# A change to a kernel

A Trainium2 kernel in Tile for eight cores. Each change is traced through the code before it is run; then its result is given, and at the end why.

## The reference

~~~python
import numpy as np
import jax
import jax.numpy as jnp
def _softmax(x, axis=-1):
    return jax.nn.softmax(x, axis=axis)
def _gelu(x):
    return jax.nn.gelu(x, approximate=True)
def _silu(x):
    return jax.nn.silu(x)
def _sigmoid(x):
    return jax.nn.sigmoid(x)
def _layernorm(x, axis=-1, eps=1e-05):
    m = jnp.mean(x, axis=axis, keepdims=True)
    v = jnp.var(x, axis=axis, keepdims=True)
    return (x - m) / jnp.sqrt(v + eps)
def _scatter_add(tgt, idx, src, axis=0):
    return tgt.at[idx].add(src)
def _segment_sum(src, seg, n):
    return jax.ops.segment_sum(src, seg, n)
kernel_name = 'mk_adaln_d1_jaxref_r8_ed8d82'
def setup_float32(seed: int=0):
    np.random.seed(seed)
    _w = jnp.asarray
    def _L0_attn_setup():
        import math
        import jax, jax.numpy as jnp
        import numpy as np
        B, T, E, H = (2, 256, 256, 16)
        D = E // H
        def _alibi_slopes(n):
            start = 2.0 ** (-2.0 ** (-(math.log2(n) - 3)))
            return np.array([start * start ** i for i in range(n)], dtype=np.float32)
        key = jax.random.key(0)
        ks = jax.random.split(key, 5)
        w_scale = 0.02
        return {'x': jax.random.normal(ks[0], (B, T, E), dtype=jnp.float32), 'Wq': jax.random.normal(ks[1], (E, E), dtype=jnp.float32) * w_scale, 'bq': jnp.zeros((E,), jnp.float32), 'Wk': jax.random.normal(ks[2], (E, E), dtype=jnp.float32) * w_scale, 'bk': jnp.zeros((E,), jnp.float32), 'Wv': jax.random.normal(ks[3], (E, E), dtype=jnp.float32) * w_scale, 'bv': jnp.zeros((E,), jnp.float32), 'Wo': jax.random.normal(ks[4], (E, E), dtype=jnp.float32) * w_scale, 'bo': jnp.zeros((E,), jnp.float32), 'slopes': jnp.asarray(_alibi_slopes(H))}
    _L0_attn_in = _L0_attn_setup()
    def _L0_ffn_setup():
        import jax, jax.numpy as jnp
        import numpy as np
        TOP_K = 4
        NUM_EXPERTS = 16
        key = jax.random.key(0)
        ks = jax.random.split(key, 6)
        B, S, H, I, E = (2, 128, 256, 224, NUM_EXPERTS)
        return {'x': jax.random.normal(ks[0], (B, S, H), dtype=jnp.float32), 'router_w': jax.random.normal(ks[1], (E, H), dtype=jnp.float32) * 0.02, 'expert_bias': jnp.zeros((E,), dtype=jnp.float32), 'gate_proj': jax.random.normal(ks[2], (E, H, I), dtype=jnp.float32) * 0.02, 'up_proj': jax.random.normal(ks[3], (E, H, I), dtype=jnp.float32) * 0.02, 'down_proj': jax.random.normal(ks[4], (E, I, H), dtype=jnp.float32) * 0.02}
    _L0_ffn_in = _L0_ffn_setup()
    _L0_c = _w((lambda *s: np.random.randn(*s).astype(np.float32) * 0.05)(1, 256))
    _L0_wmod = _w((lambda *s: np.random.randn(*s).astype(np.float32) * 0.05)(256, 6 * 256) * 256 ** (-0.5))
    _d = {'L0_attn_x': _L0_attn_in['x'], 'L0_attn_Wq': _L0_attn_in['Wq'], 'L0_attn_bq': _L0_attn_in['bq'], 'L0_attn_Wk': _L0_attn_in['Wk'], 'L0_attn_bk': _L0_attn_in['bk'], 'L0_attn_Wv': _L0_attn_in['Wv'], 'L0_attn_bv': _L0_attn_in['bv'], 'L0_attn_Wo': _L0_attn_in['Wo'], 'L0_attn_bo': _L0_attn_in['bo'], 'L0_attn_slopes': _L0_attn_in['slopes'], 'L0_ffn_router_w': _L0_ffn_in['router_w'], 'L0_ffn_expert_bias': _L0_ffn_in['expert_bias'], 'L0_ffn_gate_proj': _L0_ffn_in['gate_proj'], 'L0_ffn_up_proj': _L0_ffn_in['up_proj'], 'L0_ffn_down_proj': _L0_ffn_in['down_proj'], 'L0_c': _L0_c, 'L0_wmod': _L0_wmod}
    _x0 = _d['L0_attn_x']
    _d['L0_attn_x'] = jax.random.normal(jax.random.fold_in(jax.random.key(0), 1), (1, 1024, 256), dtype=_x0.dtype)
    del _x0
    return _d
def reference_float32(L0_attn_x, L0_attn_Wq, L0_attn_bq, L0_attn_Wk, L0_attn_bk, L0_attn_Wv, L0_attn_bv, L0_attn_Wo, L0_attn_bo, L0_attn_slopes, L0_ffn_router_w, L0_ffn_expert_bias, L0_ffn_gate_proj, L0_ffn_up_proj, L0_ffn_down_proj, L0_c, L0_wmod):
    def _L0_attn_ref(x, Wq, bq, Wk, bk, Wv, bv, Wo, bo, slopes):
        import math
        import jax, jax.numpy as jnp
        import numpy as np
        B, T, E, H = (2, 256, 256, 16)
        D = E // H
        def _alibi_slopes(n):
            start = 2.0 ** (-2.0 ** (-(math.log2(n) - 3)))
            return np.array([start * start ** i for i in range(n)], dtype=np.float32)
        b, t, e = x.shape
        h, d = (H, e // H)
        scaling = d ** (-0.5)
        q = (jnp.einsum('bte,fe->btf', x, Wq) + bq) * scaling
        k = jnp.einsum('bte,fe->btf', x, Wk) + bk
        v = jnp.einsum('bte,fe->btf', x, Wv) + bv
        q = q.reshape(b, t, h, d)
        k = k.reshape(b, t, h, d)
        v = v.reshape(b, t, h, d)
        scores = jnp.einsum('bihd,bjhd->bhij', q, k)
        pos = jnp.arange(t)
        alibi = -jnp.abs(pos[None, :] - pos[:, None]).astype(scores.dtype)
        scores = scores + slopes[:, None, None] * alibi
        probs = jax.nn.softmax(scores.astype(jnp.float32), axis=-1).astype(scores.dtype)
        out = jnp.einsum('bhij,bjhd->bihd', probs, v).reshape(b, t, e)
        return jnp.einsum('bte,fe->btf', out, Wo) + bo
    def _L0_ffn_ref(x, router_w, expert_bias, gate_proj, up_proj, down_proj):
        import jax, jax.numpy as jnp
        import numpy as np
        TOP_K = 4
        NUM_EXPERTS = 16
        logits = jnp.einsum('bsh,eh->bse', x, router_w) + expert_bias
        scores = jax.nn.softmax(logits, axis=-1)
        top_w, top_idx = jax.lax.top_k(scores, TOP_K)
        top_w = top_w / jnp.sum(top_w, axis=-1, keepdims=True)
        g = jnp.einsum('bsh,khe->bske', x, gate_proj)
        u = jnp.einsum('bsh,khe->bske', x, up_proj)
        act = jax.nn.silu(g) * u
        out = jnp.einsum('bske,keh->bskh', act, down_proj)
        sel = jnp.take_along_axis(out, top_idx[..., None], axis=2)
        return jnp.sum(sel * top_w[..., None], axis=2)
    x = L0_attn_x
    mod = (_silu(L0_c) @ L0_wmod).reshape(L0_c.shape[0], 6, 1, -1)
    sa, ca, ga, sb, cb, gb = (mod[:, 0], mod[:, 1], mod[:, 2], mod[:, 3], mod[:, 4], mod[:, 5])
    ga = (2 * (ga >= 0) - 1) * jnp.maximum(jnp.abs(ga), 0.25)
    gb = (2 * (gb >= 0) - 1) * jnp.maximum(jnp.abs(gb), 0.25)
    h = _layernorm(x, axis=-1) * (1 + ca) + sa
    x = x + ga * _L0_attn_ref(h, L0_attn_Wq, L0_attn_bq, L0_attn_Wk, L0_attn_bk, L0_attn_Wv, L0_attn_bv, L0_attn_Wo, L0_attn_bo, L0_attn_slopes)
    h = _layernorm(x, axis=-1) * (1 + cb) + sb
    x = x + gb * _L0_ffn_ref(h, L0_ffn_router_w, L0_ffn_expert_bias, L0_ffn_gate_proj, L0_ffn_up_proj, L0_ffn_down_proj)
    return x
_drawn_inputs = setup_float32
def setup_float32(seed=0):
    import zlib
    import numpy as np
    out = dict(_drawn_inputs(seed))
    spreads = {'L0_attn_bq': (0.0, 0.8),
     'L0_attn_bk': (0.0, 0.8),
     'L0_attn_bv': (0.0, 0.8),
     'L0_attn_bo': (0.0, 0.331),
     'L0_ffn_expert_bias': (0.0, 0.8)}
    factors = {'L0_attn_Wq': 8.0,
     'L0_attn_Wk': 8.0,
     'L0_attn_Wv': 8.0,
     'L0_attn_Wo': 6.051,
     'L0_attn_slopes': 8.0,
     'L0_ffn_router_w': 8.0,
     'L0_ffn_gate_proj': 8.0,
     'L0_ffn_up_proj': 8.0,
     'L0_ffn_down_proj': 8.0}
    for name, (base, spread) in spreads.items():
        noise = np.random.default_rng([zlib.crc32(name.encode()), seed]).standard_normal(out[name].shape)
        drawn = base * np.exp(spread * noise) if base else spread * noise
        out[name] = jnp.asarray(drawn.astype(out[name].dtype))
    for name, factor in factors.items():
        out[name] = (out[name] * factor).astype(out[name].dtype)
    return out
def setup_inputs():
    return {k: jnp.asarray(v).astype(jnp.bfloat16) for k, v in setup_float32(0).items()}
def reference(**inputs):
    out = reference_float32(**{k: v.astype(jnp.float32) for k, v in inputs.items()})
    return jax.tree.map(lambda v: v.astype(jnp.bfloat16), out)
~~~

## The kernel

This version passes the check below.

~~~python
import contextlib
import numpy as np
import concourse.bass as bass
from concourse import mybir
from concourse.replica_groups import get_cc_xor_peer_info
BF = mybir.dt.bfloat16
F32 = mybir.dt.float32
HF = mybir.dt.float16
ACT = mybir.ActivationFunctionType
ALU = mybir.AluOpType
SHIFT = 48.0
def input_shard_spec():
    return {}
def _tables():
    p = np.arange(128)
    ident = np.eye(128, dtype=np.float32)
    negabs = -np.abs(p[:, None] - p[None, :]).astype(np.float32)
    d = p % 32
    mq = np.zeros((128, 128), np.float32)
    mq[d < 16] = 1.0
    mq[d == 16] = -4.0 * np.arange(128)
    mq[(d == 17) | (d == 18)] = 4.0
    mq[d == 19] = -4.0 * SHIFT
    gm = np.zeros((128, 128), np.float32)
    cs = np.zeros((128, 4), np.float32)
    for h in range(16):
        gm[h, (h % 4) * 32:(h % 4) * 32 + 32] = 1.0
        cs[h, h // 4] = 1.0
    cst = np.concatenate([ident, gm, cs, negabs, mq], axis=1).astype(np.float16)
    mk = np.zeros((8, 128, 8, 128), np.float32)
    lo = np.arange(128, dtype=np.float32)
    for pid in range(8):
        for k in range(8):
            jb = (pid + k) % 8
            s = float(np.sign(pid - jb))
            mk[pid, d < 16, k, :] = 1.0
            mk[pid, d == 16, k, :] = s
            mk[pid, d == 17, k, :] = s * (jb - pid) * 128.0
            mk[pid, d == 18, k, :] = s * lo
            mk[pid, d == 19, k, :] = 1.0
    return cst, mk.reshape(8 * 128, 1024).astype(np.float16)
def kernel(tc, ins, outs):
    nc = tc.nc
    out = outs[0]
    V, S, G, T = nc.vector, nc.scalar, nc.gpsimd, nc.tensor
    x = ins["L0_attn_x"]
    cst_np, mk_np = _tables()
    cst_d = nc.inline_tensor(cst_np, name="cst_tab")
    mk_d = nc.inline_tensor(mk_np, name="mk_tab")
    es = contextlib.ExitStack()
    sb = es.enter_context(tc.sbuf_pool(name="sb", bufs=1))
    pp = es.enter_context(tc.psum_pool(name="pp", bufs=1))
    Sb = [pp.tile([128, 2, 512], F32, name=f"S{i}") for i in range(2)]
    Ob = pp.tile([128, 512], F32, name="O")
    Pj = [pp.tile([128, 512], F32, name=f"J{i}") for i in range(2)]
    Tb = pp.tile([128, 512], F32, name="Tr")
    rot = {"j": 0, "s": 0, "p": 0}
    def nxt(key, lst):
        rot[key] += 1
        return lst[rot[key] % len(lst)]
    def trv(dt):
        return Tb[:].bitcast(dt)
    def st(shape, dt, name):
        return sb.tile(shape, dt, name=name)
    xt = [st([128, 256], BF, f"xt{k}") for k in range(8)]
    ccol = st([128, 2], BF, "ccol")
    wm = st([128, 2, 1536], BF, "wm")
    cst = st([128, 516], HF, "cst")
    mk = st([128, 1024], HF, "mk")
    wqn = st([128, 2, 256], BF, "wqn")
    wkn = st([128, 2, 256], BF, "wkn")
    wvn = st([128, 2, 256], BF, "wvn")
    won = st([128, 2, 256], BF, "won")
    gk = st([16, 2, 32], BF, "gk")
    slbc = st([128, 16], BF, "slbc")
    ebbc = st([128, 16], BF, "ebbc")
    bvc = st([128, 2], BF, "bvc")
    boc = st([128, 2], BF, "boc")
    rwn = st([16, 256], BF, "rwn")
    wgu = st([128, 16, 2, 2, 224], BF, "wgu")
    wdn = st([128, 28, 256], BF, "wdn")
    junk = st([128, 512], HF, "junk")
    es.enter_context(tc.manual_schedule(engines={mybir.EngineType.PE, mybir.EngineType.Activation,
                                                 mybir.EngineType.DVE, mybir.EngineType.SP,
                                                 mybir.EngineType.Pool}))
    S.preload_act_table_set("natural_log_exp_and_others")
    V.memset(gk[:], 0.0)
    V.memset(gk[:, 0, 17:20], 1.0)
    V.memset(gk[:, 1, 16:20], 1.0)
    V.memset(junk[:], 0.0)
    WkT = st([128, 2, 16, 32], BF, "WkT")
    WqT = st([128, 2, 16, 32], BF, "WqT")
    QBD = st([128, 4, 4, 128], HF, "QBD")
    Va = st([128, 8, 16, 17], HF, "Va")
    eps = st([128, 1], F32, "eps")
    V.memset(eps[:], 1e-5)
    V.memset(WkT[:], 0.0)
    V.memset(WqT[:], 0.0)
    V.memset(QBD[:], 0.0)
    V.memset(Va[:, :, :, 16:17], 1.0)
    nc.sync.dma_start(out=ccol[:], in_=ins["L0_c"][0, :].rearrange("(p k) -> p k", k=2))
    wm_d = ins["L0_wmod"][:, :].rearrange("(p k) f -> p k f", k=2)
    def wn(ap):
        return ap.rearrange("(m p) e -> p m e", p=128)
    nc.scalar.dma_start(out=cst[:], in_=cst_d[:, :])
    nc.scalar.dma_start(out=wkn[:], in_=wn(ins["L0_attn_Wk"][:, :]))
    nc.scalar.dma_start(out=wm[:, :, 0:512], in_=wm_d[:, :, 0:512])
    pid_s = nc.sync.partition_id()
    def ldx(k):
        off = ((pid_s + k) % 8) * 128
        nc.sync.dma_start(out=xt[k][:], in_=x[0, bass.ds(off, 128), :])
    ldx(0)
    ldx(1)
    nc.scalar.dma_start(out=wqn[:], in_=wn(ins["L0_attn_Wq"][:, :]))
    nc.scalar.dma_start(out=wvn[:], in_=wn(ins["L0_attn_Wv"][:, :]))
    nc.sync.dma_start(out=mk[:], in_=mk_d[bass.ds(pid_s * 128, 128), :])
    for k in range(2, 4):
        ldx(k)
    for k in range(4, 8):
        ldx(k)
    nc.sync.dma_start(out=wm[:, :, 512:1536], in_=wm_d[:, :, 512:1536])
    nc.sync.dma_start(out=won[:], in_=wn(ins["L0_attn_Wo"][:, :]))
    nc.sync.dma_start(out=rwn[:], in_=ins["L0_ffn_router_w"][:, :])
    with nc.allow_non_contiguous_dma("small bias vectors"):
        sl = ins["L0_attn_slopes"][:]
        G.dma_start(out=gk[:, 0, 16:17], in_=sl.rearrange("(h o) -> h o", o=1))
        G.dma_start(out=gk[:, 0, 0:16], in_=ins["L0_attn_bk"][:].rearrange("(h d) -> h d", d=16))
        G.dma_start(out=gk[:, 1, 0:16], in_=ins["L0_attn_bq"][:].rearrange("(h d) -> h d", d=16))
        G.dma_start(out=slbc[:], in_=sl.partition_broadcast(128))
    gp, up, dp = ins["L0_ffn_gate_proj"], ins["L0_ffn_up_proj"], ins["L0_ffn_down_proj"]
    dpf = dp[:, :, :].rearrange("e i h -> (e i) h").rearrange("(c p) h -> p c h", p=128)
    for g in range(4):
        es4 = slice(4 * g, 4 * g + 4)
        nc.sync.dma_start(out=wgu[:, es4, 0], in_=gp[es4].rearrange("e (p k) i -> p e k i", k=2))
        nc.sync.dma_start(out=wgu[:, es4, 1], in_=up[es4].rearrange("e (p k) i -> p e k i", k=2))
        nc.sync.dma_start(out=wdn[:, 7 * g:7 * g + 7], in_=dpf[:, 7 * g:7 * g + 7])
    ident = cst[:, 0:128]
    gmk = cst[0:16, 128:256]
    csl = cst[0:16, 256:260]
    negabs = cst[:, 260:388]
    mq = cst[:, 388:516]
    def warm(n, cols=512):
        for _ in range(n):
            T.matmul(Sb[0][:, 0, 0:cols], lhsT=junk[:, 0:128], rhs=junk[:, 0:cols], start=True, stop=True)
    identb_t = st([128, 128], BF, "identb")
    mv = st([128, 8, 2], F32, "mv")
    rstd = st([128, 8], F32, "rstd")
    xh = [st([128, 2, 256], HF, f"xh{c}") for c in range(4)]
    hT = [st([128, 2, 256], HF, f"hT{c}") for c in range(4)]
    KT = [st([128, 4, 256], HF, f"KT{c}") for c in range(4)]
    Mq4 = st([128, 4, 128], HF, "Mq4")
    bst = [st([128, 6], F32, f"bst{i}") for i in range(4)]
    def ln_stats(k):
        V.bn_stats(out=bst[k % 4][:], in_=xt[k][:])
        V.bn_aggr(out=mv[:, k], in_=bst[k % 4][:])
    def ln_rstd(a, b):
        S.activation(out=rstd[:, a:b], in_=mv[:, a:b, 1], func=ACT.Ln, bias=eps[:])
        S.activation(out=rstd[:, a:b], in_=rstd[:, a:b], func=ACT.Exp, scale=-0.5)
    def ln_norm(k, eng=None):
        (eng or V).tensor_scalar(out=xh[k // 2][:, k % 2], in0=xt[k][:], scalar1=mv[:, k, 0:1],
                        scalar2=rstd[:, k:k + 1], op0=ALU.subtract, op1=ALU.mult)
    ce = st([128, 2], F32, "ce")
    sc = st([128, 2], F32, "sc")
    shl = st([128, 2, 2], BF, "shl")
    mod = st([128, 12], F32, "mod")
    mhl = st([128, 12, 2], F32, "mhl")
    wmv = wm[:].rearrange("p k (s u) -> p k s u", u=256)
    def modpart(lo, hi):
        mp = nxt("j", Pj)[:, 0:24].rearrange("p (a b) -> p a b", b=2)
        for ch in range(lo, hi):
            s, h = ch // 2, ch % 2
            for k in range(2):
                if s in (3, 4):
                    lw = wmv[:, k, s].rearrange("p (q two) -> p two q", two=2)[:, h]
                else:
                    lw = wmv[:, k, s, h * 128:(h + 1) * 128]
                T.matmul(mp[:, ch, :], lhsT=lw, rhs=shl[:, k, :], start=(ch == lo and k == 0),
                         stop=(ch == hi - 1 and k == 1), skip_group_check=True)
        V.tensor_copy(out=mhl[:, lo:hi], in_=mp[:, lo:hi])
        V.tensor_tensor(out=mod[:, lo:hi], in0=mhl[:, lo:hi, 0], in1=mhl[:, lo:hi, 1], op=ALU.add)
    def wtrans(src, dt=BF):
        ps = trv(dt)[:, 0:512].rearrange("p (k m f) -> p k m f", k=2, m=2)
        for kk in range(2):
            for m in range(2):
                T.transpose(ps[:, kk, m, :], src[:, m, kk * 128:(kk + 1) * 128],
                            identb_t[:] if dt == BF else ident)
        return ps
    def padview(ps):
        return ps.rearrange("p k m (h d) -> p k (m h) d", d=16)
    gl = st([16, 2, 4, 32], HF, "gl")
    acol = st([128, 2, 4], F32, "acol")
    def fr_trans(c, split=False):
        ps = trv(HF)[:, 0:512].rearrange("p (k t) -> p k t", k=2)
        for kk in range(2):
            for b in range(2):
                T.transpose(ps[:, kk, b * 128:(b + 1) * 128], xh[c][:, b, kk * 128:(kk + 1) * 128], ident)
        for kk in range(2):
            if split and kk == 1:
                S.activation(out=hT[c][:, kk], in_=ps[:, kk], func=ACT.Identity, bias=mod[:, kk:kk + 1],
                             scale=mod[:, 2 + kk:3 + kk])
            else:
                V.tensor_scalar(out=hT[c][:, kk], in0=ps[:, kk], scalar1=mod[:, 2 + kk:3 + kk],
                                scalar2=mod[:, kk:kk + 1], op0=ALU.mult, op1=ALU.add)
    WkTf = WkT[:].rearrange("p k h d -> p k (h d)")
    WqTf = WqT[:].rearrange("p k h d -> p k (h d)")
    WvT = st([128, 2, 256], BF, "WvT")
    def fr_k_mm(c, half):
        ps = nxt("j", Pj)[:].rearrange("p (a t) -> p a t", a=2)
        for c2 in range(2):
            cc = 2 * half + c2
            for kk in range(2):
                T.matmul(ps[:, c2], lhsT=WkTf[:, kk, cc * 128:(cc + 1) * 128], rhs=hT[c][:, kk],
                         start=(kk == 0), stop=(kk == 1))
        return ps
    def fr_k_ev(c, half, ps):
        for c2 in range(2):
            cc = 2 * half + c2
            V.scalar_tensor_tensor(out=KT[c][:, cc], in0=mk[:, c * 256:(c + 1) * 256],
                                   scalar=acol[:, 0, cc:cc + 1], in1=ps[:, c2], op0=ALU.mult, op1=ALU.add)
    def fr_k(c, half):
        fr_k_ev(c, half, fr_k_mm(c, half))
    qps = Ob[:].rearrange("p (a t) -> p a t", a=4)
    def fr_q_mm(half):
        for cc in range(2 * half, 2 * half + 2):
            T.matmul(qps[:, cc], lhsT=ident, rhs=Mq4[:, cc], start=True, stop=False)
            for kk in range(2):
                T.matmul(qps[:, cc], lhsT=WqTf[:, kk, cc * 128:(cc + 1) * 128], rhs=hT[0][:, kk, 0:128],
                         start=False, stop=(kk == 1))
    def fr_q_ev(half, r, eng):
        h2_ = slice(2 * half, 2 * half + 2)
        rs = slice(32 * r, 32 * r + 32)
        if eng is V:
            V.tensor_scalar(out=QBD[rs, h2_, r], in0=qps[rs, h2_], scalar1=0.25, scalar2=None, op0=ALU.mult)
        else:
            S.activation(out=QBD[rs, h2_, r], in_=qps[rs, h2_], func=ACT.Copy, scale=0.25)
    def fr_v(c):
        ps = nxt("j", Pj)[:].rearrange("p (a t) -> p a t", a=2)
        for b in range(2):
            for kk in range(2):
                T.matmul(ps[:, b], lhsT=hT[c][:, kk, b * 128:(b + 1) * 128], rhs=WvT[:, kk],
                         start=(kk == 0), stop=(kk == 1))
        S.activation(out=Va[:, 2 * c:2 * c + 2, :, 0:16], in_=ps.rearrange("p b (h d) -> p b h d", d=16),
                     func=ACT.Copy)
    slI = st([128, 4, 4, 128], HF, "slI")
    slv = slbc[:].rearrange("p (c r) -> p c r", r=4)
    for c in range(4):
        G.tensor_tensor(out=slI[:, c], in0=ident.unsqueeze(1).broadcast_to([128, 4, 128]),
                        in1=slv[:, c].unsqueeze(2).broadcast_to([128, 4, 128]), op=ALU.mult)
    with nc.allow_non_contiguous_dma("small bias vectors"):
        G.dma_start(out=bvc[:], in_=ins["L0_attn_bv"][:].rearrange("(k p) -> p k", p=128))
        G.dma_start(out=boc[:], in_=ins["L0_attn_bo"][:].rearrange("(k p) -> p k", p=128))
        G.dma_start(out=ebbc[:], in_=ins["L0_ffn_expert_bias"][:].partition_broadcast(128))
    land = st([128, 8, 256], BF, "land")
    warm(5)
    S.activation(out=ce[:], in_=ccol[:], func=ACT.Exp, scale=-1.0)
    V.tensor_copy(out=identb_t[:], in_=ident)
    V.tensor_scalar(out=ce[:], in0=ce[:], scalar1=1.0, scalar2=None, op0=ALU.add)
    V.reciprocal(out=ce[:], in_=ce[:])
    V.tensor_tensor(out=sc[:], in0=ce[:], in1=ccol[:], op=ALU.mult)
    V.tensor_copy(out=shl[:, :, 0], in_=sc[:])
    V.tensor_tensor(out=shl[:, :, 1], in0=sc[:], in1=shl[:, :, 0], op=ALU.subtract)
    psk = wtrans(wkn)
    S.activation(out=WkT[:, :, :, 0:16], in_=padview(psk), func=ACT.Copy)
    V.tensor_copy(out=gk[:, 1, 17:19], in_=gk[:, 0, 16:17].broadcast_to([16, 2]))
    for q in range(2):
        V.tensor_tensor(out=gl[:, q], in0=gk[:, q].unsqueeze(1).broadcast_to([16, 4, 32]),
                        in1=gmk.rearrange("p (r d) -> p r d", d=32), op=ALU.mult)
    ln_stats(0)
    ln_stats(1)
    ln_rstd(0, 2)
    warm(3)
    aps = nxt("j", Pj)[:, 0:8].rearrange("p (q c) -> p q c", q=2)
    for q in range(2):
        T.matmul(aps[:, q], lhsT=gl[:, q].rearrange("p r d -> p (r d)"), rhs=csl, start=(q == 0),
                 stop=(q == 1), skip_group_check=True)
    V.tensor_copy(out=acol[:], in_=aps)
    modpart(0, 4)
    V.tensor_scalar(out=mod[:, 2:4], in0=mod[:, 2:4], scalar1=1.0, scalar2=None, op0=ALU.add)
    psq = wtrans(wqn)
    S.activation(out=WqT[:, :, :, 0:16], in_=padview(psq), func=ACT.Copy)
    ln_norm(0)
    ln_norm(1)
    for cc in range(4):
        V.tensor_scalar(out=Mq4[:, cc], in0=mq, scalar1=acol[:, 1, cc:cc + 1], scalar2=None, op0=ALU.mult)
    warm(1)
    psv = wtrans(wvn)
    S.activation(out=WvT[:].rearrange("p k f -> p (k f)"), in_=psv.rearrange("p k m f -> p (k m f)"),
                 func=ACT.Copy)
    warm(2)
    fr_trans(0, True)
    ln_stats(2)
    ln_stats(3)
    ln_rstd(2, 4)
    warm(1)
    fr_q_mm(0)
    kp0 = fr_k_mm(0, 0)
    fr_q_mm(1)
    kp1 = fr_k_mm(0, 1)
    for r in range(4):
        fr_q_ev(0, r, S)
    fr_k_ev(0, 0, kp0)
    fr_q_ev(1, 0, V)
    fr_q_ev(1, 1, V)
    fr_k_ev(0, 1, kp1)
    ln_norm(2)
    ln_norm(3)
    def qrest():
        fr_q_ev(1, 2, S)
        fr_q_ev(1, 3, S)
    def ln47():
        for k in range(4, 8):
            ln_stats(k)
    def ln47b():
        ln_rstd(4, 8)
        for k in range(4, 8):
            ln_norm(k, G)
        G.memset(land[:], 0.0)
    Pt = [st([128, 2, 4, 128], BF, f"P{i}") for i in range(4)]
    ops_ = Ob[:, 0:272].rearrange("p (h d) -> p h d", d=17)
    def s_mm(b, hh):
        ps = nxt("s", Sb)
        c, off = b // 2, (b % 2) * 128
        for c2 in range(2):
            cc = 2 * hh + c2
            if b == 0:
                T.matmul(ps[:, c2], lhsT=negabs, rhs=slI[:, cc], start=True, stop=False)
            T.matmul(ps[:, c2], lhsT=KT[c][:, cc, off:off + 128], rhs=QBD[:, cc], start=(b != 0), stop=True)
        P = nxt("p", Pt)
        S.activation(out=P[:].rearrange("p a r q -> p a (r q)"), in_=ps[:], func=ACT.Exp)
        return P
    def pv_mm(b, hh, P, first, last):
        for c2 in range(2):
            for r in range(4):
                h = 4 * (2 * hh + c2) + r
                T.matmul(ops_[:, h], lhsT=P[:, c2, r], rhs=Va[:, b, h],
                         start=first and c2 == 0 and r == 0, stop=last and c2 == 1 and r == 3,
                         skip_group_check=True)
    def attention(order, work):
        slots = [(b, hh) for b in order for hh in range(2)]
        pend = []
        n = 0
        for i, (b, hh) in enumerate(slots):
            P = s_mm(b, hh)
            pend.append((b, hh, P))
            if work:
                f = work.pop(0)
                if f is not None:
                    f()
            if len(pend) > 1:
                pv_mm(*pend.pop(0), first=n == 0, last=False)
                n += 1
        while pend:
            pv_mm(*pend.pop(0), first=n == 0, last=True)
    sg = st([128, 2, 2], F32, "sg")
    ga = st([128, 2, 2], F32, "ga")
    wos = st([128, 2, 256], HF, "wos")
    WoT = st([128, 2, 256], HF, "WoT")
    gab = st([128, 2, 2], BF, "gab")
    xres = st([128, 256], F32, "xres")
    gbb = st([128, 256], F32, "gbb")
    rwT = st([128, 2, 16], BF, "rwT")
    def prep1():
        modpart(4, 12)
        V.tensor_scalar(out=mod[:, 8:10], in0=mod[:, 8:10], scalar1=1.0, scalar2=None, op0=ALU.add)
        gv = mod[:].rearrange("p (a s k) -> p a s k", a=2, s=3)[:, :, 2]
        V.tensor_scalar(out=sg[:], in0=gv, scalar1=0.0, scalar2=2.0, op0=ALU.is_ge, op1=ALU.mult)
        V.tensor_scalar(out=sg[:], in0=sg[:], scalar1=-1.0, scalar2=None, op0=ALU.add)
        V.tensor_tensor(out=ga[:], in0=gv, in1=sg[:], op=ALU.mult)
        V.scalar_tensor_tensor(out=ga[:], in0=ga[:], scalar=0.25, in1=sg[:], op0=ALU.max, op1=ALU.mult)
        for m in range(2):
            V.tensor_scalar(out=wos[:, m], in0=won[:, m], scalar1=ga[:, 0, m:m + 1], scalar2=None,
                            op0=ALU.mult)
        V.tensor_tensor(out=gab[:, 0], in0=ga[:, 0], in1=boc[:], op=ALU.mult)
        V.tensor_copy(out=gab[:, 1], in_=ga[:, 1])
    def prep2():
        ps = wtrans(wos, HF)
        V.tensor_copy(out=WoT[:].rearrange("p k f -> p (k f)"), in_=ps.rearrange("p k m f -> p (k m f)"))
    def prep3():
        bps = nxt("j", Pj)[:].rearrange("p (q m f) -> p q m f", q=2, m=2)
        for q in range(2):
            for m in range(2):
                T.matmul(bps[:, q, m], lhsT=gab[:, q, m:m + 1].broadcast_to([128, 128]), rhs=ident,
                         start=True, stop=True)
        V.tensor_tensor(out=xres[:], in0=bps[:, 0].rearrange("p m f -> p (m f)"), in1=xt[0][:], op=ALU.add)
        V.tensor_copy(out=gbb[:], in_=bps[:, 1].rearrange("p m f -> p (m f)"))
        rps = trv(BF)[:, 0:32].rearrange("p (k e) -> p k e", k=2)
        rwv = rwn[:].rearrange("e (p k) -> e k p", k=2)
        for k in range(2):
            T.transpose(rps[:, k], rwv[:, k], identb_t[0:16, 0:16])
        V.tensor_copy(out=rwT[:], in_=rps)
    work = [lambda: (qrest(), fr_v(0)), lambda: fr_trans(1, True), lambda: (fr_k(1, 0), ln47()),
            lambda: (fr_k(1, 1), ln47b()), lambda: fr_v(1)]
    for c in range(2, 4):
        work += [lambda c=c: fr_trans(c, True), lambda c=c: fr_k(c, 0), lambda c=c: fr_k(c, 1),
                 lambda c=c: fr_v(c)]
    work += [prep1, prep2, prep3]
    attention([1, 0, 2, 3, 4, 5, 6, 7], work)
    rz = st([128, 16], F32, "rz")
    an = st([128, 16, 16], HF, "an")
    aT = st([128, 2, 128], HF, "aT")
    x2 = st([128, 256], F32, "x2")
    bs2 = st([128, 6], F32, "bs2")
    mv2 = st([128, 2], F32, "mv2")
    rs2 = st([128, 1], F32, "rs2")
    x2h = st([128, 256], HF, "x2h")
    h2 = st([128, 2, 128], HF, "h2")
    lg = st([128, 16], F32, "lg")
    t8 = st([128, 8], F32, "t8")
    nb = st([128, 1], F32, "nb")
    zr = st([128, 16], F32, "zr")
    th = st([128, 16], F32, "th")
    dn = st([128, 16], F32, "dn")
    ex = st([128, 16], F32, "ex")
    wt = st([128, 16], F32, "wt")
    sm = st([128, 1], F32, "sm")
    def chain():
        V.reciprocal(out=rz[:], in_=ops_[:, :, 16])
        V.tensor_tensor(out=an[:], in0=ops_[:, :, 0:16], in1=rz[:].unsqueeze(2).broadcast_to([128, 16, 16]),
                        op=ALU.mult)
        anf = an[:].rearrange("p h d -> p (h d)")
        tps = trv(HF)[:, 0:256].rearrange("p (k t) -> p k t", k=2)
        for kk in range(2):
            T.transpose(tps[:, kk], anf[:, kk * 128:(kk + 1) * 128], ident)
        V.tensor_tensor(out=aT[:], in0=tps, in1=bvc[:].unsqueeze(2).broadcast_to([128, 2, 128]), op=ALU.add)
        xps = nxt("j", Pj)[:, 0:256]
        for kk in range(2):
            T.matmul(xps, lhsT=aT[:, kk], rhs=WoT[:, kk], start=(kk == 0), stop=(kk == 1))
        V.tensor_tensor(out=x2[:], in0=xps, in1=xres[:], op=ALU.add)
        V.bn_stats(out=bs2[:], in_=x2[:])
        V.bn_aggr(out=mv2[:], in_=bs2[:])
        S.activation(out=rs2[:], in_=mv2[:, 1:2], func=ACT.Ln, bias=eps[:])
        S.activation(out=rs2[:], in_=rs2[:], func=ACT.Exp, scale=-0.5)
        S.preload_act_table(ACT.Silu)
        V.tensor_scalar(out=x2h[:], in0=x2[:], scalar1=mv2[:, 0:1], scalar2=rs2[:], op0=ALU.subtract,
                        op1=ALU.mult)
        hps = trv(HF)[:, 0:256].rearrange("p (k t) -> p k t", k=2)
        x2v = x2h[:].rearrange("p (q k) -> p k q", k=2)
        for k in range(2):
            T.transpose(hps[:, k], x2v[:, k], ident)
        for k in range(2):
            V.tensor_scalar(out=h2[:, k], in0=hps[:, k], scalar1=mod[:, 8 + k:9 + k],
                            scalar2=mod[:, 6 + k:7 + k], op0=ALU.mult, op1=ALU.add)
    def router():
        lps = nxt("j", Pj)[:, 0:16]
        for k in range(2):
            T.matmul(lps, lhsT=h2[:, k], rhs=rwT[:, k], start=(k == 0), stop=(k == 1))
        V.tensor_tensor(out=lg[:], in0=lps, in1=ebbc[:], op=ALU.add)
        V.max(out=t8[:], in_=lg[:])
        V.tensor_scalar(out=nb[:], in0=t8[:, 0:1], scalar1=-0.5, scalar2=None, op0=ALU.mult)
        V.memset(t8[:, 4:8], 3.0e38)
        S.activation(out=th[:], in_=lg[:], func=ACT.Tanh, bias=nb[:], scale=0.5)
        V.match_replace(out=zr[:], in_to_replace=t8[:], in_values=lg[:], imm_value=-3.0e38)
        V.tensor_scalar(out=dn[:], in0=th[:], scalar1=-1.0, scalar2=1.0, op0=ALU.mult, op1=ALU.add)
        V.reciprocal(out=dn[:], in_=dn[:])
        V.scalar_tensor_tensor(out=ex[:], in0=th[:], scalar=1.0, in1=dn[:], op0=ALU.add, op1=ALU.mult)
        V.scalar_tensor_tensor(out=wt[:], in0=zr[:], scalar=-3.0e38, in1=ex[:], op0=ALU.is_equal,
                               op1=ALU.mult, accum_out=sm[:])
        V.reciprocal(out=sm[:], in_=sm[:])
        V.tensor_scalar(out=wt[:], in0=wt[:], scalar1=sm[:], scalar2=None, op0=ALU.mult)
    act = st([128, 16 * 224], BF, "act")
    actT = st([128, 28, 128], BF, "actT")
    silb = [st([128, 2, 224], BF, f"sil{i}") for i in range(2)]
    fps = Ob[:, 0:256]
    def gu_mm(pr):
        ps = nxt("s", Sb)
        for e2 in range(2):
            for k in range(2):
                T.matmul(ps[:, e2, 0:448], lhsT=h2[:, k], rhs=wgu[:, 2 * pr + e2, :, k, :],
                         start=(k == 0), stop=(k == 1))
        return ps
    def gu_act(pr, ps):
        sl_ = silb[pr % 2]
        S.activation(out=sl_[:], in_=ps[:, :, 0:224], func=ACT.Silu)
        for e2 in range(2):
            e = 2 * pr + e2
            V.scalar_tensor_tensor(out=act[:, e * 224:(e + 1) * 224], in0=ps[:, e2, 224:448],
                                   scalar=wt[:, e:e + 1], in1=sl_[:, e2], op0=ALU.mult, op1=ALU.mult)
    def gu(pr):
        gu_act(pr, gu_mm(pr))
    def tr(g, half):
        c0, n = (7 * g, 4) if half == 0 else (7 * g + 4, 3)
        bank = Tb if half == 0 else nxt("j", Pj)
        ps = bank[:].bitcast(BF)[:, 0:512].rearrange("p (a t) -> p a t", a=4)
        for j in range(n):
            T.transpose(ps[:, j], act[:, (c0 + j) * 128:(c0 + j + 1) * 128], identb_t[:])
        if half == 0:
            S.activation(out=actT[:, c0:c0 + n], in_=ps[:, 0:n], func=ACT.Copy)
        else:
            V.tensor_copy(out=actT[:, c0:c0 + n], in_=ps[:, 0:n])
    def down(g):
        for j in range(7):
            ch = 7 * g + j
            T.matmul(fps, lhsT=actT[:, ch], rhs=wdn[:, ch], start=(ch == 0), stop=(ch == 27))
    def ffn():
        p0 = gu_mm(0)
        router()
        p1 = gu_mm(1)
        gu_act(0, p0)
        gu_act(1, p1)
        for g in range(4):
            if g < 3:
                gu(2 * g + 2)
            tr(g, 0)
            if g < 3:
                gu(2 * g + 3)
            tr(g, 1)
            if g > 0:
                down(g - 1)
        down(3)
    chain()
    ffn()
    y = st([128, 256], F32, "y")
    yb = st([128, 256], BF, "yb")
    V.tensor_tensor(out=y[:], in0=fps, in1=gbb[:], op=ALU.mult)
    V.tensor_tensor(out=yb[:], in0=y[:], in1=x2[:], op=ALU.add)
    with tc.collective(replica_groups=[list(range(8))], shared_outs=[land[:]], sems=1) as cc:
        for arm in tc.SwitchCoreId([mybir.EngineType.Pool], n=128):
            rank = arm.logical % 8
            base = arm.logical - rank
            if rank == 0:
                tot = 0
                for r in range(1, 8):
                    info = get_cc_xor_peer_info(base + r, r, node_id_4=arm.node_id_4)
                    tot += bin(info.peer_dma_mask).count("1")
                cc.wait_entry_barrier(synchronizes=[land[:]])
                cc.wait_inc(cc.sems[0], tot, acquire=[land[:]])
            else:
                info = get_cc_xor_peer_info(base + rank, rank, node_id_4=arm.node_id_4)
                cc.remote_dma(land[:, rank, :], yb[:], remote_sem=cc.sems[0], pid=info.peer_pid,
                              routing_id=info.peer_routing_id, dma_engine_mask=info.peer_dma_mask)
    nc.sync.dma_start(out=out[0, 0:128, :], in_=yb[:])
    nc.scalar.dma_start(out=out[0, 128:1024, :].rearrange("(r p) f -> p r f", p=128), in_=land[:, 1:8, :])
    es.close()
~~~

## The check

Each version is built for the chip and then run in the instruction-level simulator with its race detector on. The run must end, and the outputs must be finite and agree with the reference within bounds. A version can fail by a data race, a semaphore race, a deadlock, NaN or inf, wrong values, a read of memory that it has not written, or a refusal by the build. The simulator fills memory that was never written with NaN and refuses most reads of bytes that still belong to an earlier tile. Tile gives a tile its slot at its first write; tiles of one tag take their slots in the order in which the code first writes them, while other ready work may be reordered; a deadlock over slots is found when the kernel is built.

## Change 1, to the kernel above

~~~diff
--- before.py
+++ after.py
@@ -98,13 +98,11 @@
     V.memset(WqT[:], 0.0)
     V.memset(QBD[:], 0.0)
     V.memset(Va[:, :, :, 16:17], 1.0)
-    nc.sync.dma_start(out=ccol[:], in_=ins["L0_c"][0, :].rearrange("(p k) -> p k", k=2))
     wm_d = ins["L0_wmod"][:, :].rearrange("(p k) f -> p k f", k=2)
     def wn(ap):
         return ap.rearrange("(m p) e -> p m e", p=128)
     nc.scalar.dma_start(out=cst[:], in_=cst_d[:, :])
     nc.scalar.dma_start(out=wkn[:], in_=wn(ins["L0_attn_Wk"][:, :]))
-    nc.scalar.dma_start(out=wm[:, :, 0:512], in_=wm_d[:, :, 0:512])
     pid_s = nc.sync.partition_id()
     def ldx(k):
         off = ((pid_s + k) % 8) * 128
@@ -112,6 +110,7 @@
     ldx(0)
     ldx(1)
     nc.scalar.dma_start(out=wqn[:], in_=wn(ins["L0_attn_Wq"][:, :]))
+    nc.scalar.dma_start(out=wm[:, :, 0:512], in_=wm_d[:, :, 0:512])
     nc.scalar.dma_start(out=wvn[:], in_=wn(ins["L0_attn_Wv"][:, :]))
     nc.sync.dma_start(out=mk[:], in_=mk_d[bass.ds(pid_s * 128, 128), :])
     for k in range(2, 4):
@@ -123,6 +122,7 @@
     nc.sync.dma_start(out=rwn[:], in_=ins["L0_ffn_router_w"][:, :])
     with nc.allow_non_contiguous_dma("small bias vectors"):
         sl = ins["L0_attn_slopes"][:]
+        G.dma_start(out=ccol[:], in_=ins["L0_c"][0, :].rearrange("(p k) -> p k", k=2))
         G.dma_start(out=gk[:, 0, 16:17], in_=sl.rearrange("(h o) -> h o", o=1))
         G.dma_start(out=gk[:, 0, 0:16], in_=ins["L0_attn_bk"][:].rearrange("(h d) -> h d", d=16))
         G.dma_start(out=gk[:, 1, 0:16], in_=ins["L0_attn_bq"][:].rearrange("(h d) -> h d", d=16))
@@ -139,9 +139,9 @@
     csl = cst[0:16, 256:260]
     negabs = cst[:, 260:388]
     mq = cst[:, 388:516]
-    def warm(n, cols=512):
+    def warm(n, cols=512, bank=None):
         for _ in range(n):
-            T.matmul(Sb[0][:, 0, 0:cols], lhsT=junk[:, 0:128], rhs=junk[:, 0:cols], start=True, stop=True)
+            T.matmul((Sb[0][:, 0] if bank is None else bank)[:, 0:cols], lhsT=junk[:, 0:128], rhs=junk[:, 0:cols], start=True, stop=True)
     identb_t = st([128, 128], BF, "identb")
     mv = st([128, 8, 2], F32, "mv")
     rstd = st([128, 8], F32, "rstd")
@@ -178,8 +178,8 @@
                          stop=(ch == hi - 1 and k == 1), skip_group_check=True)
         V.tensor_copy(out=mhl[:, lo:hi], in_=mp[:, lo:hi])
         V.tensor_tensor(out=mod[:, lo:hi], in0=mhl[:, lo:hi, 0], in1=mhl[:, lo:hi, 1], op=ALU.add)
-    def wtrans(src, dt=BF):
-        ps = trv(dt)[:, 0:512].rearrange("p (k m f) -> p k m f", k=2, m=2)
+    def wtrans(src, dt=BF, bank=None):
+        ps = (Tb[:] if bank is None else bank).bitcast(dt)[:, 0:512].rearrange("p (k m f) -> p k m f", k=2, m=2)
         for kk in range(2):
             for m in range(2):
                 T.transpose(ps[:, kk, m, :], src[:, m, kk * 128:(kk + 1) * 128],
@@ -252,68 +252,67 @@
         G.dma_start(out=ebbc[:], in_=ins["L0_ffn_expert_bias"][:].partition_broadcast(128))
     land = st([128, 8, 256], BF, "land")
     warm(5)
+    V.tensor_copy(out=identb_t[:], in_=ident)
     S.activation(out=ce[:], in_=ccol[:], func=ACT.Exp, scale=-1.0)
-    V.tensor_copy(out=identb_t[:], in_=ident)
+    psk = wtrans(wkn)
+    S.activation(out=WkT[:, :, :, 0:16], in_=padview(psk), func=ACT.Copy)
     V.tensor_scalar(out=ce[:], in0=ce[:], scalar1=1.0, scalar2=None, op0=ALU.add)
     V.reciprocal(out=ce[:], in_=ce[:])
     V.tensor_tensor(out=sc[:], in0=ce[:], in1=ccol[:], op=ALU.mult)
     V.tensor_copy(out=shl[:, :, 0], in_=sc[:])
     V.tensor_tensor(out=shl[:, :, 1], in0=sc[:], in1=shl[:, :, 0], op=ALU.subtract)
-    psk = wtrans(wkn)
-    S.activation(out=WkT[:, :, :, 0:16], in_=padview(psk), func=ACT.Copy)
+    ln_stats(0)
+    ln_stats(1)
+    ln_rstd(0, 2)
     V.tensor_copy(out=gk[:, 1, 17:19], in_=gk[:, 0, 16:17].broadcast_to([16, 2]))
     for q in range(2):
         V.tensor_tensor(out=gl[:, q], in0=gk[:, q].unsqueeze(1).broadcast_to([16, 4, 32]),
                         in1=gmk.rearrange("p (r d) -> p r d", d=32), op=ALU.mult)
-    ln_stats(0)
-    ln_stats(1)
-    ln_rstd(0, 2)
-    warm(3)
+    warm(2)
+    psq = wtrans(wqn, bank=Sb[1][:, 0])
+    S.activation(out=WqT[:, :, :, 0:16], in_=padview(psq), func=ACT.Copy)
     aps = nxt("j", Pj)[:, 0:8].rearrange("p (q c) -> p q c", q=2)
     for q in range(2):
         T.matmul(aps[:, q], lhsT=gl[:, q].rearrange("p r d -> p (r d)"), rhs=csl, start=(q == 0),
                  stop=(q == 1), skip_group_check=True)
     V.tensor_copy(out=acol[:], in_=aps)
+    ln_norm(0)
+    ln_norm(1)
+    warm(2)
     modpart(0, 4)
     V.tensor_scalar(out=mod[:, 2:4], in0=mod[:, 2:4], scalar1=1.0, scalar2=None, op0=ALU.add)
-    psq = wtrans(wqn)
-    S.activation(out=WqT[:, :, :, 0:16], in_=padview(psq), func=ACT.Copy)
-    ln_norm(0)
-    ln_norm(1)
+    fr_trans(0, True)
+    psv = wtrans(wvn, bank=Sb[1][:, 1])
+    S.activation(out=WvT[:].rearrange("p k f -> p (k f)"), in_=psv.rearrange("p k m f -> p (k m f)"),
+                 func=ACT.Copy)
     for cc in range(4):
         V.tensor_scalar(out=Mq4[:, cc], in0=mq, scalar1=acol[:, 1, cc:cc + 1], scalar2=None, op0=ALU.mult)
-    warm(1)
-    psv = wtrans(wvn)
-    S.activation(out=WvT[:].rearrange("p k f -> p (k f)"), in_=psv.rearrange("p k m f -> p (k m f)"),
-                 func=ACT.Copy)
-    warm(2)
-    fr_trans(0, True)
-    ln_stats(2)
-    ln_stats(3)
-    ln_rstd(2, 4)
     warm(1)
     fr_q_mm(0)
     kp0 = fr_k_mm(0, 0)
     fr_q_mm(1)
     kp1 = fr_k_mm(0, 1)
+    ln_stats(2)
     for r in range(4):
         fr_q_ev(0, r, S)
     fr_k_ev(0, 0, kp0)
+    ln_stats(3)
+    ln_rstd(2, 4)
     fr_q_ev(1, 0, V)
     fr_q_ev(1, 1, V)
     fr_k_ev(0, 1, kp1)
     ln_norm(2)
     ln_norm(3)
+    for k in range(4, 8):
+        ln_stats(k)
     def qrest():
         fr_q_ev(1, 2, S)
         fr_q_ev(1, 3, S)
-    def ln47():
-        for k in range(4, 8):
-            ln_stats(k)
     def ln47b():
         ln_rstd(4, 8)
+    def ln47c():
         for k in range(4, 8):
-            ln_norm(k, G)
+            ln_norm(k)
         G.memset(land[:], 0.0)
     Pt = [st([128, 2, 4, 128], BF, f"P{i}") for i in range(4)]
     ops_ = Ob[:, 0:272].rearrange("p (h d) -> p h d", d=17)
@@ -388,8 +387,8 @@
         for k in range(2):
             T.transpose(rps[:, k], rwv[:, k], identb_t[0:16, 0:16])
         V.tensor_copy(out=rwT[:], in_=rps)
-    work = [lambda: (qrest(), fr_v(0)), lambda: fr_trans(1, True), lambda: (fr_k(1, 0), ln47()),
-            lambda: (fr_k(1, 1), ln47b()), lambda: fr_v(1)]
+    work = [lambda: (qrest(), fr_v(0)), lambda: (fr_trans(1, True), ln47b()), lambda: fr_k(1, 0),
+            lambda: (fr_k(1, 1), ln47c()), lambda: fr_v(1)]
     for c in range(2, 4):
         work += [lambda c=c: fr_trans(c, True), lambda c=c: fr_k(c, 0), lambda c=c: fr_k(c, 1),
                  lambda c=c: fr_v(c)]
@@ -418,10 +417,12 @@
         V.tensor_tensor(out=an[:], in0=ops_[:, :, 0:16], in1=rz[:].unsqueeze(2).broadcast_to([128, 16, 16]),
                         op=ALU.mult)
         anf = an[:].rearrange("p h d -> p (h d)")
+        warm(3)
         tps = trv(HF)[:, 0:256].rearrange("p (k t) -> p k t", k=2)
         for kk in range(2):
             T.transpose(tps[:, kk], anf[:, kk * 128:(kk + 1) * 128], ident)
         V.tensor_tensor(out=aT[:], in0=tps, in1=bvc[:].unsqueeze(2).broadcast_to([128, 2, 128]), op=ALU.add)
+        warm(2)
         xps = nxt("j", Pj)[:, 0:256]
         for kk in range(2):
             T.matmul(xps, lhsT=aT[:, kk], rhs=WoT[:, kk], start=(kk == 0), stop=(kk == 1))
@@ -433,6 +434,7 @@
         S.preload_act_table(ACT.Silu)
         V.tensor_scalar(out=x2h[:], in0=x2[:], scalar1=mv2[:, 0:1], scalar2=rs2[:], op0=ALU.subtract,
                         op1=ALU.mult)
+        warm(9)
         hps = trv(HF)[:, 0:256].rearrange("p (k t) -> p k t", k=2)
         x2v = x2h[:].rearrange("p (q k) -> p k q", k=2)
         for k in range(2):
@@ -441,6 +443,7 @@
             V.tensor_scalar(out=h2[:, k], in0=hps[:, k], scalar1=mod[:, 8 + k:9 + k],
                             scalar2=mod[:, 6 + k:7 + k], op0=ALU.mult, op1=ALU.add)
     def router():
+        warm(1)
         lps = nxt("j", Pj)[:, 0:16]
         for k in range(2):
             T.matmul(lps, lhsT=h2[:, k], rhs=rwT[:, k], start=(k == 0), stop=(k == 1))
@@ -492,8 +495,8 @@
             ch = 7 * g + j
             T.matmul(fps, lhsT=actT[:, ch], rhs=wdn[:, ch], start=(ch == 0), stop=(ch == 27))
     def ffn():
+        router()
         p0 = gu_mm(0)
-        router()
         p1 = gu_mm(1)
         gu_act(0, p0)
         gu_act(1, p1)
~~~

### Trace

1. The diff, hunk by hunk.
 - DMA hunks: `ccol` moves from `nc.sync` to `G`. `wm[:, :, 0:512]` stays on `nc.scalar` but now follows `wqn`.
 - `warm` gains `bank`, with default `Sb[0][:, 0]`. `wtrans` gains `bank`, with default `Tb[:]`.
 - Prologue: `identb_t`, `psk`, `ln_stats(0..1)`, `psq` (now in `Sb[1][:, 0]`), `ln_norm(0..1)`, `modpart(0, 4)`, `fr_trans(0)`, `psv` (now in `Sb[1][:, 1]`) and `Mq4` are reordered.
 - Statistics: `ln_stats(2..7)` move. `ln47` is removed, and `ln47b` is split into `ln47b` and `ln47c`. Norms 4 to 7 go from Pool to Vector.
 - `chain` and `router` gain `warm` calls that write `Sb[0][:, 0]`. `ffn` calls `router()` before `gu_mm(0)`.

2. DMA moves. `ccol` has one writer, the `G.dma_start`, traced before `S.activation(out=ce[:], in_=ccol[:], ...)` and before `V.tensor_tensor(out=sc[:], in0=ce[:], in1=ccol[:], ...)`. Tile derives both waits from the tile accesses. The transfer neither casts nor transposes, so the software path is legal: the Trainium skill's DMA page ties only casts and accumulates to that path and only transposes to the other. Each partition reads two adjacent bf16 values.
 The two `wm` writes cover columns 0:512 and 512:1536. `modpart(0, 4)` uses s = 0 and 1, so columns 0 to 511; `modpart(4, 12)` uses s = 2 to 5, so 512 to 1535. Every read is covered by an earlier traced write, whatever order the DMAs complete in.

3. Are the new operands well formed? `Sb[0][:, 0]` is [128, 512] F32 and `[:, 0:cols]` with cols = 512 is the same 2 KiB bank as before. For `wtrans`, `Sb[1][:, 0]` is a [128, 512] F32 view; the bitcast gives 1024 bf16 and `[:, 0:512]` takes 1 KiB. `Sb[1][:, 1]` begins 2 KiB into the tile, a bank boundary. The four transposes land at 2-byte columns 0, 128, 256 and 384, each with an even run from a 4-byte boundary, so the skill's PSUM rule about transposed pairs is met. The output dtype equals the bf16 input, with `identb_t` as identity. Readers are ACT copies, and ACT may read PSUM at any element-aligned dtype. Space is unchanged: S0 and S1 take four banks, O, J0, J1 and Tr the other four.

4. Does `identb_t` exist before its first use? `V.tensor_copy(out=identb_t[:], in_=ident)` now precedes `psk = wtrans(wkn)`, and `cst` was loaded by the first scalar DMA. Yes.

5. Prologue reads in the new order. `gl` needs `gk`, whose memsets, DMAs and the `gk[:, 1, 17:19]` copy all come earlier. `acol` follows the `aps` matmuls.
 `ln_norm(0)` and `ln_norm(1)` need `mv` and `rstd[:, 0:2]`, written by `ln_stats(0)`, `ln_stats(1)` and `ln_rstd(0, 2)` above. `modpart(0, 4)` needs `shl`, whose two columns are written by V after `ce`. The `+1.0` on `mod[:, 2:4]` still stands before `fr_trans(0, True)`. `Mq4` is written after `acol` and before `fr_q_mm(0)`. `WqT`, `WkT` and `WvT` are filled before their matmuls; pad columns 16 to 31 keep their memset zeros. Nothing is read before its producer.

6. Does the J rotation bring two live users onto one bank? `rot["j"]` starts at 0: `aps` takes J1, `modpart` J0, `kp0` J1, `kp1` J0, and `fr_v(0)` J1. `aps` is copied to `acol` before `kp0`; `mp` is copied to `mhl` before `kp1`; `kp0` is evacuated by `fr_k_ev(0, 0, kp0)` before `fr_v(0)`. No live value is overwritten in program order, and the cross-engine reuse is a tracked dependency within each tile.

7. Does `Sb[1]` still hold psq or psv when attention takes it? The first `nxt("s", Sb)` returns index 1, so `s_mm(1, 0)` writes both banks of Sb[1]. The ACT copies to `WqT` and `WvT` are traced earlier and read the same tile, so the matmul has a write-after-read wait. Its first matmul per bank is the `KT` one with `start=(b != 0)`, true for b = 1. For b = 0 the `negabs` matmul starts. The `start` clears the bits the transposes left, so accumulation is sound. Between psq and psv the PE writes bank 1 while ACT may read bank 0; the skill's collision rule concerns one bank × quadrant, so different banks are clean.

8. Tr bank. `psk` and then `fr_trans(0)` use it. `WkT` is copied out by ACT before the transposes in trace order. `fr_trans` with split has V read kk = 0 and ACT kk = 1 of one bank; Tile serialises same-bank accesses of two engines within a tensor. The next user, `fr_trans(1)`, comes after both. Closed.

9. Statistics. Scratch is `bst[k % 4]`, so k = 4 reuses bst0 after `bn_aggr` for k = 0, all on V in trace order with a tracked dependency. `mv[:, 4:8]` is written before attention starts; `ln47b` at work index 1 makes `rstd[:, 4:8]` on ACT; `ln47c` at index 3 writes xh[2] and xh[3] on V. The first reader is `fr_trans(2)` at index 5, then `fr_trans(3)` at index 9. xh[1] is normalised before attention and read at index 1.
 `ln_norm(k)` with `eng=None` selects V, and both scalars are F32 [128, 1], the shared dtype the skill requires. No reference to the deleted `ln47` remains: the work list now names `ln47b` and `ln47c`.

10. Attention by slots. Slot 0 (b 1, hh 0) reads QBD cc 0 and 1, evacuated by `fr_q_ev(0, r, S)`; the work then runs `qrest` and `fr_v(0)`. Slot 1 (hh 1) reads cc 2 and 3, complete after `qrest`. Slot 4 (b 2) reads KT[1] cc 0 and 1, made by work index 2; slot 5 needs cc 2 and 3 from index 3. The first PV of b 2 is at slot 5, after `fr_v(1)` at index 4. Slot 15 (b 7) reads KT[3] from indices 10 and 11. The `land` memset runs once on Pool at index 3, well before the collective.

11. Do the tail warm matmuls damage live data? After 16 slots the last `s_mm` wrote Sb[0], read by the Exp of slot 15. `warm(3)` in `chain` is traced after that Exp, so it waits for it; P already lives in SBUF. `warm(2)` and `warm(9)` touch only Sb[0] bank 0, while the tail values are in Tr, J, O and SBUF. `warm(1)` in `router` precedes `gu_mm(0)` (count 17, Sb[1]) and `gu_mm(1)` (count 18, Sb[0]), whose first matmul has `start=(k == 0)`. Their operand `junk` is zeroed and never rewritten, so no NaN arises.

12. Router ahead of `gu_mm(0)`. `h2`, `rwT` and `ebbc` exist by then. `wt` is finished before `gu_act(0, p0)`. `lps` takes the next J after `xps`, since `gu_mm` rotates only "s"; `tr` continues that rotation unchanged. ACT still runs Tanh before Silu.

13. Can the in-order queues cycle? Every producer of a moved consumer is traced earlier, so waits point only backwards in one trace order. The collective's `tot`, `cc.sems[0]` and entry barrier are untouched. V and Pool norms compute the same two operations, and the warm results are never read, so values stay put.

14. Weighing: no fault was found. The riskiest new access is `psv` and `psq` in Sb[1] under the first score matmuls; it closes on the ACT copies into `WqT` and `WvT`, traced before `ps = nxt("s", Sb)`, and on `start=(b != 0)`. A residual doubt is the bitcast of an offset PSUM view, which is aligned and in bounds. The forecast is a pass.

Verdict before the run: it passes the check (chance of passing: 90 in 100).

### Result

The version passed the check.

## Why change 1 passed

A near version produced NaN or inf:

~~~text
concourse.bass_interp.WorkerFailure: Worker process crashed during simulation: 1 (exit code 1), 2 (exit code 1), 3 (exit code 1), 4 (exit code 1), 5 (exit code 1), 6 (exit code 1), 7 (exit code 1), 8 (exit code 1)
Worker 1 raised bass_rust.NonfiniteError: S1_101 has 118 nan elements, 0.1800537109375%
(The other workers' errors are in this exception's `raised`, and on stderr.)
~~~

From that version to this one:

~~~diff
--- before.py
+++ after.py
@@ -284,4 +284,6 @@
     fr_trans(0, True)
     psv = wtrans(wvn, bank=Sb[1][:, 1])
+    S.activation(out=WvT[:].rearrange("p k f -> p (k f)"), in_=psv.rearrange("p k m f -> p (k m f)"),
+                 func=ACT.Copy)
     for cc in range(4):
         V.tensor_scalar(out=Mq4[:, cc], in0=mq, scalar1=acol[:, 1, cc:cc + 1], scalar2=None, op0=ALU.mult)
@@ -307,6 +309,4 @@
         fr_q_ev(1, 2, S)
         fr_q_ev(1, 3, S)
-        S.activation(out=WvT[:].rearrange("p k f -> p (k f)"), in_=psv.rearrange("p k m f -> p (k m f)"),
-                     func=ACT.Copy)
     def ln47b():
         ln_rstd(4, 8)
~~~

The place where this could most easily have broken is `psv = wtrans(wvn, bank=Sb[1][:, 1])`, because attention's first score tile is that same S1. `nxt("s", Sb)` first raises the count to 1, so `s_mm(1, 0)` writes `Sb[1]`, with c2 = 1 landing on psv's bank. The deciding rule comes from the code: a copy out of a shared bank must be traced before the next write to the bytes it reads.

Here the ACT copy into `WvT` directly follows the transposes, so Tile orders the score matmul after it. In the near version the copy stood in `qrest`. `attention` runs `P = s_mm(b, hh)` first and pops `work` afterwards, so the copy came after psv had been overwritten by fp32 scores and read their halves as bf16.

The message fits: "S1_101 has 118 nan elements", and 118 of 65,536 is 0.18005 %. 65,536 is 128 × 512, the size of psv's bf16 view. An arbitrary low half of an fp32 score can be a bf16 NaN pattern. The message gives no instruction id, but the place of this copy is the only thing that differs between the two versions, and the version with the copy moved passed.

psq, in `Sb[1][:, 0]`, is safe for the same reason: its copy to `WqT` precedes attention.

On a chip. No chip run of this version is shown, and a pass in the simulator leaves that open.

The trace in hindsight. Step 7 decided it, by tracing the ACT copy of psv ahead of `s_mm(1, 0)`.

Two details are false, without changing the outcome. Step 7: "clears the bits the transposes left"; the Trainium skill's PSUM page says a transpose with 2-byte output sets no bits. Step 10: "Slot 15 (b 7) reads KT[3] from indices 10 and 11"; slot 15 has hh = 1 and reads only cc 2 and 3, from index 11, and the first slot to read KT[3] is 12.

The result settles step 14's doubt: the build and simulator accept the bitcast of an offset PSUM view.

To carry over. When a transpose result is moved into a PSUM bank that a later loop rotates through, find the rotation's first index and check that the copy out is traced before that first write, counting work callbacks as running after the slot's score matmuls.
